# A change to a kernel

A Trainium2 kernel in raw Bass. Each change is traced through the code before it is run; then its result is given, and at the end why.

## The inputs

From the reference program:

~~~python
kernel_name = 'mk_decoder_postln_d4_seqx_r8_6f4fea'
~~~

The reference program's inputs, by name, type and shape:

~~~text
x: float32 [16, 128, 256]
ctx_2048: float32 [16, 128, 256]
mask_BxSxS2_ff0: float32 [16, 128, 128]
L0_attn_Wq: float32 [256, 2048]
L0_attn_Wk: float32 [256, 2048]
L0_attn_Wv: float32 [256, 2048]
L0_attn_Wa: float32 [256, 16]
L0_attn_ba: float32 [16]
L0_attn_Wb: float32 [256, 16]
L0_attn_bb: float32 [16]
L0_attn_Wg: float32 [256, 2048]
L0_attn_Wo: float32 [2048, 256]
L0_attn_qconv_w: float32 [2048, 1, 4]
L0_attn_qconv_b: float32 [2048]
L0_attn_kconv_w: float32 [2048, 1, 4]
L0_attn_kconv_b: float32 [2048]
L0_attn_vconv_w: float32 [2048, 1, 4]
L0_attn_vconv_b: float32 [2048]
L0_attn_ln_g: float32 [128]
L0_attn_ln_b: float32 [128]
L0_xattn_Wq: float32 [256, 256]
L0_xattn_bq: float32 [256]
L0_xattn_Wk: float32 [256, 256]
L0_xattn_bk: float32 [256]
L0_xattn_Wv: float32 [256, 256]
L0_xattn_bv: float32 [256]
L0_ffn_ln_gamma: float32 [256]
L0_ffn_ln_beta: float32 [256]
L0_ffn_spline_bases: float32 [64, 4, 16]
L0_ffn_spline_slopes: float32 [64, 4, 16]
L0_ffn_output_scale: float32 [64]
L1_attn_W_Q: float32 [16, 256, 16]
L1_attn_W_K: float32 [16, 256, 16]
L1_attn_W_V: float32 [16, 256, 16]
L1_attn_W_G: float32 [256, 256]
L1_attn_W_O: float32 [256, 256]
L1_attn_gn_weight: float32 [256]
L1_attn_gn_bias: float32 [256]
L1_xattn_wq: float32 [256, 256]
L1_xattn_bq: float32 [256]
L1_xattn_wkv: float32 [512, 256]
L1_xattn_bkv: float32 [512]
L1_xattn_wp: float32 [256, 256]
L1_xattn_bp: float32 [256]
L1_ffn_wq_gate: int32 [704, 256]
L1_ffn_s_gate: float32 [704]
L1_ffn_wq_up: int32 [704, 256]
L1_ffn_s_up: float32 [704]
L1_ffn_wq_down: int32 [256, 704]
L1_ffn_s_down: float32 [256]
L2_attn_w_q_down: float32 [192, 256]
L2_attn_q_norm_w: float32 [192]
L2_attn_w_q_up: float32 [3072, 192]
L2_attn_w_kv_down: float32 [128, 256]
L2_attn_kv_norm_w: float32 [64]
L2_attn_w_kv_up: float32 [4096, 64]
L2_attn_w_o: float32 [256, 2048]
L2_ffn_W_g: float32 [1024, 256]
L2_ffn_W_u: float32 [1024, 256]
L2_ffn_W_d: float32 [256, 1024]
L3_attn_W_in: float32 [8512, 256]
L3_attn_conv_w: float32 [4352, 1, 4]
L3_attn_conv_b: float32 [4352]
L3_attn_dt_bias: float32 [64]
L3_attn_A_log: float32 [64]
L3_attn_D_param: float32 [64]
L3_attn_norm_w: float32 [4096]
L3_attn_W_out: float32 [256, 4096]
L3_xattn_gamma: float32 []
L3_ffn_W1: float32 [1024, 256]
L3_ffn_B1: float32 [1024]
L3_ffn_W2: float32 [256, 1024]
L3_ffn_B2: float32 [256]
~~~

## The kernel

This version passes the check below. Parts that the changes do not touch are left out, as marked.

~~~python
import math
from contextlib import ExitStack
import numpy as np
import concourse.bass as bass
from concourse import mybir
F32 = mybir.dt.float32
BF16 = mybir.dt.bfloat16
I32 = mybir.dt.int32
ALU = mybir.AluOpType
ACT = mybir.ActivationFunctionType
AX = mybir.AxisListType
NB = 16
T = 128
D = 256
# ... lines 15 to 19 left out
        self.sem, self.base, self.total, self.seen = sem, base, total, 0
    def at(self, n):
        assert 0 < n <= self.total, (n, self.total)
        return self.sem, self.base + n
# ... lines 24 to 29 left out
        self.sem, self.n = sem, 0
# ... lines 31 to 34 left out
def bc(ap, n, inner=False):
    if inner:
        return ap.unsqueeze(2).broadcast_to([ap.shape[0], ap.shape[1], n])
    return ap.unsqueeze(1).broadcast_to([ap.shape[0], n, ap.shape[1]])
def g4(ap):
    return ap.rearrange("p (b t) -> p b t", b=4)
def blk(j, n=128):
    return slice(n * j, n * j + n)
class Core:
    BASE = 16512
    def __init__(self, nc, ctx, ins, out):
        self.nc, self.ctx, self.ins, self.out = nc, ctx, ins, out
        self.names, self.low, self.hole, self.spare, self.newest = 0, self.BASE, (0, 0), {}, None
        self.X = self.at("X", [128, NB, D], F32)
# ... lines 49 to 55 left out
        self.R = self.at("R", [128, 4, D], F32)
        self.st = self.at("st", [128, 4, 12], F32)
        self.rsq = self.at("rsq", [128, 16], F32)
        self.free0 = self.low
        self.ps = ctx.enter_context(nc.psum_tensor("ps", [128, 8, 512], F32))
        sem = lambda name: ctx.enter_context(nc.semaphore(name))
# ... lines 62 to 67 left out
        self.own = {e: sem("own_" + e) for e in ("scalar", "vector", "gpsimd")}
        self.room = {}
    def at(self, name, shape, dt, off=None):
        size = int(np.prod(shape[1:])) * (2 if dt == BF16 else 4)
        size = -(-size // 32) * 32
        if off is None:
            if self.low < self.hole[1] and self.low + size > self.hole[0]:
                self.low = self.hole[1]
            off, self.low = self.low, self.low + size
        self.names += 1
        assert off + size <= 229360, (name, off + size)
        return self.nc.alloc_sbuf_tensor_at(f"{name}_{self.names}", list(shape), dt, offset=off)
    def f32(self, name, *shape):
        return self.at(name, [128, *shape], F32)
# ... lines 82 to 85 left out
        sem, base = spare.pop(0) if spare else (self.ctx.enter_context(self.nc.semaphore(f"{engine}_{name}")), 0)
# ... lines 87 to 90 left out
    def bank(self, n):
        return self.ps[:, n, :]
# ... lines 93 to 138 left out
    def rsqrt(self, dve, own, x, eps, w, scale=None):
        y, v, a = w
        if scale is None:
            o = own(dve.tensor_scalar(v, x, eps, None, ALU.add))
        else:
            o = own(dve.tensor_scalar(v, x, scale, eps, ALU.mult, ALU.add))
        dve.wait_ge(own.sem, o)
        o = own(dve.tensor_scalar(y.bitcast(I32), v.bitcast(I32), 1, None, ALU.logical_shift_right))
        dve.wait_ge(own.sem, o)
        o = own(dve.tensor_scalar(y.bitcast(I32), y.bitcast(I32), -1.0, 1597463007.0, ALU.mult, ALU.add))
        for _ in range(3):
            dve.wait_ge(own.sem, o)
            o = own(dve.scalar_tensor_tensor(out=a, in0=y, scalar=-0.5, in1=y, op0=ALU.mult, op1=ALU.mult))
            dve.wait_ge(own.sem, o)
            o = own(dve.tensor_tensor(a, a, v, ALU.mult))
            dve.wait_ge(own.sem, o)
            o = own(dve.scalar_tensor_tensor(out=y, in0=a, scalar=1.5, in1=y, op0=ALU.add, op1=ALU.mult))
        return o
# ... lines 157 to 167 left out
    def moments(self, dve, own, rows, st, sw, eps):
        o = self.moments_of(dve, own, rows, st)
        dve.wait_ge(own.sem, o)
        return self.rsqrt_of(dve, own, st, sw, eps)
    def norm_vector(self, dve, own, n, g, sums, R=None):
        R = R or self.R
        o = self.moments(dve, own, [(R[:, j, :], sums[j]) for j in range(4)], self.st, self.rsq, 1e-5)
        dve.wait_ge(own.sem, o)
        self.scale_vector(dve, g, R)
    def scale_vector(self, dve, g, R):
        for j in range(4):
            x = dve.tensor_scalar(self.X[:, 4 * g + j, :], R[:, j, :], self.st[:, j, 6:7], self.rsq[:, j:j + 1],
                                  ALU.subtract, ALU.mult)
        x.then_inc(*self.xn.up)
class Stage:
    LOADS, PLACE, REST, EARLY, ASIDE = 1, 0, None, False, {}
    def __init__(self, core, n):
        self.c, self.n, self.signals, self.prev, self.next, core.newest = core, n, {}, core.newest, None, self
        if self.prev:
            self.prev.next = self
        self.ins, self.ps = core.ins, core.ps
        core.low, core.hole = core.free0 + self.PLACE, (0, 0)
# ... lines 190 to 210 left out
        for to, of in pairs:
# ... lines 212 to 215 left out
    def columns(self, pe, out, w, g):
        for j in range(2):
            t = pe.matmul(out, w[:, j, :], self.c.xT[:, j, blk(g, 512)], start=j == 0, stop=j == 1)
        return t
    def rows(self, pe, out, w, b):
        for j in range(2):
            t = pe.matmul(out, self.c.xT[:, j, blk(b)], w[:, j, :], start=j == 0, stop=j == 1)
        return t
class Delta(Stage):
# ... lines 225 to 231 left out
        self.wv, self.wg, self.wo = c.sets(6, "dwv", 2, 128), c.sets(6, "dwg", 2, 128), c.sets(6, "dwo", D)
        self.id32 = c.f32("did", 32, 32)
        at, self.first, self.batch = 0, [], []
# ... lines 235 to 284 left out
    def blocks_out(self, sp, m):
        P = 16 * self.BATCHES[m]
        sp.wait_ge(*self.sub.at(m + 1))
        if m >= 2:
            last = self.first[m - 1] - 1
# ... lines 290 to 295 left out
    def blocks_in(self, sp, v):
# ... lines 297 to 299 left out
        for k in range(4):
            of = self.TTd[m % 2, v - self.first[m], :, k, :, :].rearrange("b c t -> c b t")
            sp.dma_start(g4(self.TT[v % 4][blk(k, 32), :])[:, :, blk(k, 32)], of).then_inc(self.t_sem[v % 4], 16)
        for k in range(3):
            of = self.Td[m % 2, v - self.first[m], :, k, :, :].rearrange("b t c -> t b c")
# ... lines 305 to 318 left out
        self.G, self.O, self.L, self.GO = c.sets(2, "dG", 512), c.sets(2, "dO", 512), c.f32("dL", 512), c.f32("dGO", 512)
        self.TT, self.T, self.X = c.sets(4, "dTT", 512), c.sets(4, "dT", 4, 64), c.sets(2, "dX", 4, 64)
        self.NB, self.TB, self.TTB, self.tmp = c.f32("dNB", 32, 32), c.f32("dTB", 32, 32), c.f32("dTTB", 32, 32), c.f32("dtmp", 256)
        self.s8, self.sw = c.sets(2, "dst", 4, 8), c.sets(2, "dsw", 12)
        over = lambda name, ring, dt, off=0: c.at(name, [128, 512], dt, offs[ring] + off)
        self.A, self.B1, self.cum, self.Bt = over("dA", 13, F32), over("dB1", 13, F32, 2048), over("dcum", 12, F32), over("dBt", 12, F32, 2048)
        self.hi, self.mid, self.lo = (over("d" + n, 11, BF16, 1024 * k) for k, n in enumerate(("hi", "mid", "lo")))
# ... lines 326 to 335 left out
        self.wc, self.on, self.os, self.gt, self.ex = s("w", U), s("o", U), s("o_turned", U), s("gate", U), s("exp", U)
# ... lines 337 to 349 left out
        c, bank, room = self.c, self.c.bank, self.c.room
# ... lines 351 to 364 left out
        room[2] = room[3] = self.cummed.at(1)
        room[4] = self.cols.at(1)
        pe.wait_ge(*self.blank.at(1))
        for step, u, r, g, h in self.order():
# ... lines 369 to 471 left out
    def scalar(self, act, own):
        c, bank, small = self.c, self.c.bank, self.small
# ... lines 474 to 486 left out
        for step, u, r, g, h in self.order():
# ... lines 488 to 553 left out
            elif step == "on":
                st, sw = self.s8[s], self.sw[s]
# ... lines 556 to 568 left out
    def vector(self, dve, own):
        c, bank, col, small = self.c, self.c.bank, self.col, self.small
        scale = math.log(128.0 ** -1 / 4)
        def then(ins):
            dve.wait_ge(own.sem, own(ins))
# ... lines 574 to 615 left out
        for step, u, r, g, h in self.order():
# ... lines 617 to 637 left out
            elif step in ("s0", "s1"):
                i = int(step[1])
                dve.wait_ge(*self.sc.at(2 * u + i + 1))
                if i == 0:
                    dve.wait_ge(*self.ex.at(u + 1))
                    dve.wait_ge(*self.blank.at(1))
                    if u >= self.RING:
                        dve.wait_ge(*self.o.at(u - self.RING + 1))
                        m = self.batch[u - self.RING]
                        dve.wait_ge(self.n_sem[m % 2], 64 * sum(self.BATCHES[k] for k in range(m % 2, m + 1, 2)))
# ... lines 648 to 651 left out
            elif step == "o":
                st, sw, p = self.s8[s], self.sw[s], bank(4)
# ... lines 654 to 658 left out
                dve.scalar_tensor_tensor(out=st[:, :, 0:1].rearrange("p a b -> p (a b)"), in0=st[:, :, 6:7].rearrange("p a b -> p (a b)"),
                                         scalar=-1.0, in1=sw[:, 0:4], op0=ALU.mult, op1=ALU.mult).then_inc(*self.rs.up)
            elif step == "ot":
                dve.wait_ge(*self.os.at(u + 1))
                dve.wait_ge(*self.gt.at(u + 1))
# ... lines 664 to 675 left out
            elif step == "stats":
                dve.wait_ge(*self.summed.at(g + 1))
                last = c.moments(dve, own, [(c.R[:, j, :], 0) for j in range(4)], c.st, c.rsq, 1e-5)
            elif step == "scale":
                dve.wait_ge(own.sem, last)
                c.scale_vector(dve, g, c.R)
    def gpsimd(self, pool, own):
        def then(ins):
            pool.wait_ge(own.sem, own(ins))
# ... lines 685 to 704 left out
class SelfAttention(Stage):
# ... lines 706 to 717 left out
        self.mask, self.R = c.f32("amask", NB, T), [c.R, c.f32("aR", 4, D)]
        self.QK, self.V = c.sets(2, "aQK", 2, 2, 512), c.sets(2, "aV", 4, D)
        self.S, self.P, self.PT, self.m = c.sets(2, "aS", 4, T), c.sets(2, "aP", 4, T), c.sets(2, "aPT", 512), c.sets(2, "am", 12)
        t, s, v = ((lambda name, n, e=e: self.sig(e, name, n)) for e in ("tensor", "scalar", "vector"))
        self.qk, self.vp, self.sc, self.pt, self.o = t("qk", 16), t("v", 8), t("s", 4), t("pt", 4), t("o", 4)
        self.qkc, self.ex, self.ptc = s("qk", 16), s("exp", 4), s("pt", 4)
        self.vc, self.sm, self.mx, self.su = v("v", 8), v("s", 4), v("max", 4), v("sum", 4)
# ... lines 725 to 729 left out
    def tensor(self, pe):
        c, bank, room = self.c, self.c.bank, self.c.room
        pe.wait_ge(self.dma[0], 48)
        for step, g, s in self.order():
            if step == "qk":
                pe.wait_ge(*c.xt_ready(self.n, g))
                for i in range(4):
                    pe.wait_ge(*room[i])
                    self.columns(pe, bank(i), self.w[:, i // 2, :, blk(i % 2)], g).then_inc(*self.qk.up)
# ... lines 739 to 762 left out
            elif step == "o":
                pe.wait_ge(*self.ptc.at(g + 1))
                pe.wait_ge(*self.vc.at(2 * g + 2))
# ... lines 766 to 775 left out
    def scalar(self, act, own):
        c, bank = self.c, self.c.bank
        act.wait_ge(*c.xn.at(4 * self.n))
        act.wait_ge(self.dma[0], 48)
        for step, g, s in self.order():
            if step == "qk":
                if g >= 2:
                    act.wait_ge(*self.sc.at(g - 1))
                for i in range(4):
                    act.wait_ge(*self.qk.at(4 * g + i + 1))
# ... lines 786 to 801 left out
    def vector(self, dve, own):
        c, bank = self.c, self.c.bank
        dve.wait_ge(self.dma[0], 48)
        for step, g, s in self.order():
            m = self.m[s]
            if step == "v":
                for h in range(2):
                    dve.wait_ge(*self.vp.at(2 * g + h + 1))
                    dve.tensor_tensor(self.V[s][:, blk(h, 2), :], bank(4 + h).rearrange("p (b d) -> p b d", b=2),
                                      bc(self.bv[:, :], 2), ALU.add).then_inc(*self.vc.up)
            elif step == "s":
                dve.wait_ge(*self.sc.at(g + 1))
                dve.wait_ge(self.dma[1], 16)
                dve.scalar_tensor_tensor(out=self.S[s][:, :, :], in0=g4(bank(6)), scalar=1.0 / 16, in1=self.mask[:, blk(g, 4), :],
                                         op0=ALU.mult, op1=ALU.add).then_inc(*self.sm.up)
                dve.wait_ge(*self.sm.at(g + 1))
                dve.tensor_reduce(m[:, 0:4], self.S[s][:, :, :], AX.X, ALU.max, negate=True).then_inc(*self.mx.up)
# ... lines 819 to 831 left out
class Spline(Stage):
# ... lines 833 to 847 left out
        self.cm, self.cn, self.pen, self.ts, self.ky = (c.sets(2, "s" + n, 4, 64) for n in ("cm", "cn", "pen", "ts", "ky"))
        self.cs, self.oc, self.m = c.sets(2, "scs", 4, 8), c.sets(2, "soc", 4, 8), c.sets(2, "sm", 32)
        self.s8, self.sw = c.sets(2, "sst", 4, 8), c.sets(2, "ssw", 12)
        self.ohT, self.GT = c.sets(2, "sohT", 512), c.sets(2, "sGT", 4, 132)
# ... lines 852 to 855 left out
        self.tr, self.oht, self.gt = t("runs", 1), t("oh", 4), t("gt", 8)
        self.sgs, self.sign, self.ohc, self.gtc = s("sig", 1), s("sign", 4), s("oh", 4), s("gt", 8)
# ... lines 858 to 869 left out
    def tensor(self, pe):
        c, bank, room = self.c, self.c.bank, self.c.room
        self.before(pe)
        for step, g, s in self.order():
# ... lines 874 to 886 left out
            elif step == "grid":
                pe.wait_ge(*self.ohc.at(g + 1))
                pe.wait_ge(*self.tabs.at(1))
                for h in range(2):
# ... lines 891 to 894 left out
                    t.then_inc(*self.gt.up)
# ... lines 896 to 898 left out
    def scalar(self, act, own):
        c, bank = self.c, self.c.bank
# ... lines 901 to 903 left out
        for step, g, s in self.order():
# ... lines 905 to 910 left out
            elif step == "grid":
                for h in range(2):
                    act.wait_ge(*self.gt.at(2 * g + h + 1))
                    act.copy(self.GT[s][:, blk(h, 2), 0:131],
                             bank(3 + h)[:, 0:264].rearrange("p (b n) -> p b n", b=2)[:, :, 0:131]).then_inc(*self.gtc.up)
            elif step == "close" and g < 3:
                c.turn_scalar(act, self.n, g, (5, 6))
    def vector(self, dve, own):
        c, bank, run, BIG = self.c, self.c.bank, self.run, self.BIG
# ... lines 920 to 922 left out
        dve.tensor_reduce(self.sg[:, :], self.sl[:, :, :], AX.X, ALU.add).then_inc(*self.sums.up)
        own(dve.memset(run[:, :, :], -BIG))
        def then(ins):
            dve.wait_ge(own.sem, own(ins))
        for step, g, s in self.order():
            bs = blk(g, 4)
            XN, oh, xs, m, sw, st = self.XN[s], self.oh[:, bs, :], self.xs[:, bs, :], self.m[s], self.sw[s], self.s8[s]
            cs, oc, ky, ts, pen = self.cs[s], self.oc[s], self.ky[s], self.ts[s], self.pen[s]
            if step == "norm":
# ... lines 932 to 937 left out
                dve.tensor_tensor(XN[:, :, :], XN[:, :, :], bc(self.gb[:, 0, :], 4), ALU.mult).then_inc(*self.xg.up)
            elif step == "score":
# ... lines 940 to 950 left out
                dve.tensor_tensor(oh, ky[:, :, :], bc(m[:, 4:8], 64, True), ALU.is_equal).then_inc(*self.one.up)
# ... lines 952 to 966 left out
            elif step == "table":
                dve.wait_ge(*self.tr.at(1))
                dve.tensor_reduce(self.tab[:, 130:131], bank(0)[0:64, 0:128], AX.X, ALU.max)
                dve.tensor_reduce(self.tab[:, 129:130], bank(0)[0:64, 128:256], AX.X, ALU.max, negate=True).then_inc(*self.tabs.up)
            elif step in ("look", "close"):
                v4 = lambda a: a[:, :].rearrange("p (b j) -> p b j", j=4)
                GT, u, y, r, z, xl, bsel, ssel, dl, den, eq, prd = (
# ... lines 974 to 976 left out
            if step == "look":
                dve.wait_ge(*self.gtc.at(2 * g + 2))
# ... lines 979 to 1008 left out
    def gpsimd(self, pool, own):
        self.before(pool)
        pool.wait_ge(self.dma[0], 64)
        for step, g, s in self.order():
            if step == "norm":
                pool.wait_ge(*self.xg.at(g + 1))
                pool.tensor_tensor(self.XN[s][:, :, :], self.XN[s][:, :, :], bc(self.gb[:, 1, :], 4), ALU.add).then_inc(*self.xb.up)
            elif step == "sign":
                pool.wait_ge(*self.sign.at(g + 1))
                pool.wait_ge(*self.sgs.at(1))
                pool.tensor_tensor(self.W[s][:, :, :], self.W[s][:, :, :], bc(self.sg[:, :], 4), ALU.mult).then_inc(*self.sgn.up)
            elif step == "score":
                pool.wait_ge(*self.one.at(g + 1))
                bs = blk(g, 4)
                pool.tensor_tensor(self.PR[s][:, :, :].rearrange("p b (t j) -> p (b t) j", j=4),
                                   self.XN[s][:, :, :].rearrange("p b (t j) -> p (b t) j", j=4),
                                   bc(self.oh[:, bs, :].rearrange("p b t -> p (b t)"), 4, True), ALU.mult).then_inc(*self.pr.up)
class Retention(Stage):
    PLACE, REST, EARLY = 145440, 0, True
    ROOM = 136768
    def weights(self):
        c = self.c
        self.w, self.gn = c.f32("rw", 7, 2, D), c.f32("rgn", 2, 2)
        self.xp, self.dm = c.f32("rxp", 4, T), c.f32("rdm", 16, T)
    def load(self, sp):
        i = self.ins
        self.may_load(sp)
        pairs = [(self.w[:, :, :, :], i["r_w"].rearrange("n (c p) f -> p n c f", p=128)), (self.dm[:, :, :], i["c_decay"])]
        pairs += [(self.xp[blk(h, 64), :, :], i["c_xpos"][1::2]) for h in range(2)]
        pairs += [(self.gn[:, n, h:h + 1], i["r_gn"][0:1, n, blk(h)].rearrange("o p -> p o")) for n in range(2) for h in range(2)]
        self.fetch(sp, 0, *pairs)
    def buffers(self):
        c = self.c
        self.QT, self.KT, self.V = c.sets(2, "rQT", 2, 512), c.sets(2, "rKT", 2, 512), c.sets(2, "rV", 4, 2, D)
# ... lines 1043 to 1080 stand in the diff
        for step, u, k in self.order():
            g, j = divmod(u, 4) if step in ("s", "o", "y") else (u, 0)
            gs, s, ts = g % 2, u % 2, blk(j)
            if step == "qk":
# ... lines 1085 to 1104 stand in the diff
                room[k] = self.gk.at(2 * g + k + 1)
            elif step == "s":
                pe.wait_ge(*self.qe.at(u + 1))
                pe.wait_ge(*self.qk.at(2 * g + 2))
                for r in range(4):
                    pe.wait_ge(*room[2 + r])
                for i in range(2):
                    for r in range(4):
                        t = pe.matmul(bank(2 + r), self.KT[gs][blk(r, 32), i, ts], self.QE[s][blk(r, 32), i, :, :], start=i == 0, stop=i == 1)
                t.then_inc(*self.sc.up)
                for r in range(4):
                    room[2 + r] = self.rt.at(u + 1)
            elif step == "o":
                pe.wait_ge(*room[6])
                pe.wait_ge(*self.rt.at(u + 1))
                pe.wait_ge(*self.vc.at(2 * g + 2))
                for i in range(2):
                    for e in range(2):
                        for r in range(4):
                            t = pe.matmul(bank(6)[blk(r, 32), blk(i)], self.V[gs][:, j, e, 128 * i + 32 * r:128 * i + 32 * r + 32],
                                          self.Rt[s][:, 8 * i + 2 * r + e, :], start=e == 0, stop=e == 1)
                t.then_inc(*self.o.up)
            elif step == "y":
                pe.wait_ge(*self.yc.at(u + 1))
                for i in range(2):
                    t = pe.transpose(bank(6)[:, blk(2 + i)], self.Y[s][:, i, :], c.ident[:, :])
# ... lines 1131 to 1137 stand in the diff
                        t = pe.transpose(bank(7)[:, blk(2 * x + i)], self.Cn[gs][:, 2 * k + x, blk(i)], c.ident[:, :])
# ... lines 1139 to 1145 stand in the diff
                        t = pe.matmul(bank(7)[:, blk(x, 256)], self.GT[gs][:, i, blk(2 * k + x)], self.w[:, 6, i, :], start=i == 0, stop=i == 1)
                t.then_inc(*self.wo.up)
                room[7] = self.sm.at(2 * g + k + 1)
            elif step == "turn":
                c.turn_tensor(pe, self.n, g, (7, 0))
        for b in range(8):
            room[b] = c.xt.at(8 * self.n + 16)
    def scalar(self, act, own):
        c, bank = self.c, self.c.bank
        act.wait_ge(*c.xn.at(4 * self.n))
        act.wait_ge(self.dma[0], 128)
        pairs = lambda a: a.rearrange("p b (g e d) -> p b g e d", e=2, d=16)
        for step, u, k in self.order():
            g, j = divmod(u, 4) if step in ("qe", "o", "y") else (u, 0)
            gs, s = g % 2, u % 2
            if step == "last":
                c.turn_scalar(act, self.n - 1, u, (6, 7))
            elif step == "qe":
                act.wait_ge(*self.qk.at(2 * g + 1))
                if u >= 2:
                    act.wait_ge(*self.sc.at(u - 1))
                for e in range(4):
                    a = act.activation(self.QE[s][:, :, e, :], self.QT[gs][:, :, blk(j)], ACT.Identity, scale=self.par[:, 16 + e:17 + e])
                a.then_inc(*self.qe.up)
            elif step == "v":
                act.wait_ge(*self.vm.at(2 * g + k + 1))
                if g == 0 and k == 0:
                    act.wait_ge(*self.vz.at(1))
                if g >= 2:
# ... lines 1175 to 1186 stand in the diff
                if u >= 2:
                    act.wait_ge(*self.yt.at(u - 1))
                act.copy(self.Y[s][:, :, :], bank(6)[:, 0:256].rearrange("p (i t) -> p i t", i=2)).then_inc(*self.yc.up)
            elif step == "y":
                act.wait_ge(*self.yt.at(u + 1))
                if g >= 2 and j == 0:
                    act.wait_ge(*self.gt.at(2 * g - 2))
                    act.wait_ge(*self.nv.at(g - 1))
                act.copy(self.Cn[gs][:, j, :], bank(6)[:, 256:512])
                act.activation(self.Sq[gs][:, j, :], bank(6)[:, 256:512], ACT.Square).then_inc(*self.cn.up)
            elif step == "gt":
                act.wait_ge(*self.gt.at(2 * g + k + 1))
                if g >= 2:
                    act.wait_ge(*self.wo.at(2 * g - 2))
                p = bank(7).rearrange("p (j i t) -> p j i t", j=2, i=2)
                for i in range(2):
                    a = act.activation(self.GT[gs][:, i, blk(k, 256)].rearrange("p (j t) -> p j t", j=2), p[:, :, i, :], ACT.Identity,
                                       scale=self.gn[:, 0, i:i + 1], bias=self.gn[:, 1, i:i + 1])
                a.then_inc(*self.gtc.up)
            elif step == "turn":
                c.turn_scalar(act, self.n, g, (7, 0))
    def vector(self, dve, own):
        c, bank = self.c, self.c.bank
        dve.wait_ge(self.dma[0], 128)
        def then(ins):
            dve.wait_ge(own.sem, own(ins))
# ... lines 1213 to 1228 stand in the diff
                dve.tensor_tensor(e8(Q), p, bc(self.xp[:, 2 * k, :], 8), ALU.mult)
                then(dve.tensor_tensor(e8(self.M), p, bc(self.xp[:, 2 * k + 1, :], 8), ALU.mult))
# ... lines 1231 to 1236 stand in the diff
                    dve.wait_ge(*self.o.at(u - 1))
# ... lines 1238 to 1261 stand in the diff
            x = pool.memset(V[:, :, :, :], 0.0)
        x.then_inc(*self.vz.up)
class Cross(Stage):
    PLACE, REST, EARLY, LOADS = 109056, 0, True, 2
    def weights(self):
        c = self.c
        self.wr, self.wkv, self.b, self.bv, self.bp = c.f32("cwr", 4, D), c.f32("cwkv", 2, 512), c.f32("cb", 4), c.f32("cbv", D), c.f32("cbp", D)
        self.par, self.rp, self.ctx = c.f32("cpar", 2), c.f32("crp", 2, T), c.f32("cctx", NB, D)
    def load(self, sp):
# ... lines 1271 to 1273 left out
        self.fetch(sp, 0, (self.wr[:, 0:2, :], cp("L1_xattn_wq")), (self.wr[:, 2:4, :], cp("L1_xattn_wp")), (self.wkv[:, :, :], cp("x_wkv")),
                   (self.b[:, :], i["x_b"]), (self.bv[:, :], i["x_bv"]), (self.bp[:, :], i["x_bp"].broadcast_to([128, D])),
                   (self.par[:, :], i["c_par"]), (self.rp[:, :, :], i["c_rowpar"]))
        self.fetch(sp, 1, (self.ctx[:, :, :], i["ctx_2048"].rearrange("b t d -> t b d")))
    def buffers(self):
        c = self.c
        self.wT, self.kb, self.qb, self.row, self.ws = c.f32("xwT", 2, 512), c.f32("xkb", 2, 2), c.f32("xqb", 2, 2), c.f32("xrow", 2), c.f32("xws", 12)
        self.QE, self.KE, self.VE, self.O, self.q12 = (c.sets(2, "x" + n, *z) for n, *z in (
            ("QE", 2, 2, 512), ("KE", 2, 2, 512), ("VE", 4, 2, D), ("O", 4, D), ("q12", 12)))
        self.XB, self.XA, self.XT, self.CT, self.OT, self.V = c.f32("xXB", 4, D), c.f32("xXA", 4, D), c.f32("xXT", 2, 512), c.f32("xCT", 2, 512), c.f32("xOT", 2, 512), c.f32("xV", 4, D)
        self.E, self.Y, self.MX, self.rc = c.sets(2, "xE", 4, 4, T), c.sets(2, "xY", 3, T), c.sets(2, "xMX", 2, T), c.sets(2, "xrc", 16)
# ... lines 1285 to 1287 left out
        self.sc, self.sh, self.tr, self.o, self.yt, self.otr, self.wo = (
            t("scores", 16), t("largest", 16), t("turned", 32), t("o", 16), t("y", 16), t("ot", 8), t("wo", 4))
        self.wtc, self.ctc, self.kc, self.vk, self.xtc, self.qc = s("w", 2), s("c", 8), s("k", 8), s("v", 8), s("x", 8), s("q", 8)
        self.ex, self.yc, self.otc = s("exp", 32), s("y", 16), s("ot", 8)
        self.ready, self.wa, self.xa, self.mx, self.xs, self.on, self.oa, self.sum = (
            v("ready", 1), v("w", 1), v("x", 4), v("max", 16), v("shift", 16), v("o", 16), v("oq", 4), v("sum", 4))
        self.wq, self.xq, self.oq, self.ve, self.xb = p("w", 1), p("x", 4), p("oq", 4), p("v", 4), p("xb", 4)
    def order(self):
# ... lines 1296 to 1303 left out
        for t in range(NB + 9):
            a, b = shared(t // 4 + 1)[t % 4] if t < 12 else (None, None)
            g, k = divmod(t - 6, 4)
            late = (("oq",), ("ot",), ("wo",), ("turn",))[k] if 0 <= g < 4 else ()
# ... lines 1308 to 1322 left out
    def scales(self, dve, own, out, x, s):
        n = x.shape[1]
        am, sc, rc = s[:, 0:n], s[:, n:2 * n], s[:, 2 * n:3 * n]
        dve.wait_ge(own.sem, own(dve.tensor_reduce(am, x, AX.X, ALU.max, apply_absolute_value=True)))
# ... lines 1327 to 1331 left out
    def rounded(self, pool, own, x, s):
        n = x.shape[1]
        pool.wait_ge(own.sem, own(pool.tensor_scalar(x, x, MAGIC, 127.0, ALU.subtract, ALU.min)))
# ... lines 1335 to 1338 left out
        c, room = self.c, self.c.room
# ... lines 1340 to 1351 left out
    def tensor(self, pe):
        c, bank, room = self.c, self.c.bank, self.c.room
        self.before(pe)
        pe.wait_ge(self.dma[0], 128)
        for step, u, k in self.order():
# ... lines 1357 to 1454 left out
            elif step == "wo":
# ... lines 1456 to 1462 left out
                t.then_inc(*self.wo.up)
# ... lines 1464 to 1467 left out
    def scalar(self, act, own):
        c, bank = self.c, self.c.bank
        self.before(act)
        act.wait_ge(self.dma[0], 128)
        for step, u, k in self.order():
# ... lines 1473 to 1517 left out
            elif step == "ot":
                if g:
                    act.wait_ge(*self.wo.at(g))
# ... lines 1521 to 1523 left out
    def vector(self, dve, own):
        c, bank = self.c, self.c.bank
        self.before(dve)
        dve.wait_ge(self.dma[0], 128)
        for step, u, k in self.order():
# ... lines 1529 to 1565 left out
            elif step == "y":
# ... lines 1567 to 1574 left out
                dve.tensor_tensor(self.O[gs][:, j, :].rearrange("p (h d) -> p h d", d=16), bank(7)[:, 0:256].rearrange("p (h d) -> p h d", d=16),
                                  bc(self.rc[y][:, :], 16, True), ALU.mult).then_inc(*self.on.up)
# ... lines 1577 to 1579 left out
            elif step == "wo":
                dve.wait_ge(*self.wo.at(g + 1))
# ... lines 1582 to 1584 left out
                a.then_inc(*self.sum.up)
                dve.wait_ge(*self.sum.at(g + 1))
                c.norm_vector(dve, own, self.n, g, [0] * 4)
    def gpsimd(self, pool, own):
# ... lines 1589 to 1591 left out
        for step, u, k in self.order():
# ... lines 1593 to 1599 left out
            elif step == "v" and k == 1:
# ... lines 1601 to 1603 left out
                pool.wait_ge(own.sem, own(pool.tensor_tensor(self.V[:, :, :], self.V[:, :, :], bc(self.bv[:, :], 4), ALU.add)))
# ... lines 1605 to 1610 left out
            elif step == "oq":
                pool.wait_ge(*self.oa.at(g + 1))
                self.rounded(pool, own, self.O[gs][:, :, :], self.q12[1]).then_inc(*self.oq.up)
                if g:
                    pool.wait_ge(*self.sum.at(g))
                pool.tensor_tensor(self.XB[:, :, :], c.X[:, blk(g, 4), :], bc(self.bp[:, :], 4), ALU.add).then_inc(*self.xb.up)
class Gated(Stage):
# ... lines 1618 to 1632 left out
        self.G, self.H = c.sets(2, "fG", 512), c.sets(2, "fH", 6, 512)
        t, s, v, p = ((lambda name, n, e=e: self.sig(e, name, n)) for e in ("tensor", "scalar", "vector", "gpsimd"))
        self.pj, self.dw, self.gs, self.hs = t("proj", 48), t("down", 4), s("silu", 24), v("h", 24)
# ... lines 1636 to 1646 left out
    def tensor(self, pe):
        c, bank, room = self.c, self.c.bank, self.c.room
        for step, g, n in self.order():
            M = 128 if n < 5 else 64
            if step == "h":
                if n == 0:
                    pe.wait_ge(*c.xt_ready(self.n, g))
                for e in range(2):
# ... lines 1655 to 1658 left out
                    self.columns(pe, bank(b)[0:M, :], self.gu[:, e, :, 128 * n:128 * n + M], g).then_inc(*self.pj.up)
# ... lines 1660 to 1677 left out
    def scalar(self, act, own):
        c, bank = self.c, self.c.bank
        self.before(act)
        act.wait_ge(self.dma[0], 96)
        for step, g, n in self.order():
            M, u = 128 if n < 5 else 64, 6 * g + n
            if step == "h":
# ... lines 1685 to 1687 left out
                act.activation(self.G[u % 2][0:M, :], bank(2 * (n % 2))[0:M, :], ACT.Silu, scale=self.s[0:M, n:n + 1]).then_inc(*self.gs.up)
            elif step == "turn":
                c.turn_scalar(act, self.n, g, (6, 7))
    def vector(self, dve, own):
        c, bank = self.c, self.c.bank
# ... lines 1693 to 1696 left out
        for step, g, n in self.order():
# ... lines 1698 to 1705 left out
            elif step == "dn":
                dve.wait_ge(*self.dw.at(g + 1))
                sums = [own(dve.tensor_tensor(c.R[:, x, :], bank(4 + x // 2)[:, blk(x % 2, 256)], c.X[:, 4 * g + x, :], ALU.add))
# ... lines 1709 to 1713 left out
        def then(ins):
            pool.wait_ge(own.sem, own(ins))
# ... lines 1716 to 1719 left out
class Latent(Stage):
# ... lines 1721 to 1727 left out
        self.wo, self.cs = c.f32("lwo", 16, D), c.f32("lcs", 2, T)
# ... lines 1729 to 1748 left out
        self.up, self.sc, self.pt, self.o, self.acc = t("up", 96), t("s", 64), t("p", 64), t("o", 32), t("acc", 32)
        self.ac, self.bcs, self.sqs, self.kept = s("a", 4), s("b", 4), s("sq", 4), s("kept", 12)
        self.lat, self.ex, self.otc = s("lat", 64), s("exp", 64), s("o", 32)
        self.cn, self.rot, self.kr, self.m2, self.qa = v("cn", 4), v("rot", 8), v("kr", 4), v("m2", 32), v("qa", 64)
# ... lines 1753 to 1758 left out
        for step, g in shared(0):
# ... lines 1760 to 1773 left out
    def tensor(self, pe):
        c, bank, room = self.c, self.c.bank, self.c.room
        self.before(pe)
        pe.wait_ge(self.dma[1], 112)
        for step, g, u, e in self.order():
            s, gs, pr = u % 4, g % 2, u % 8
            if step == "a":
                n, i = divmod(g, 2)
                rows = 64 if i else 128
# ... lines 1783 to 1873 left out
    def scalar(self, act, own):
        c, bank = self.c, self.c.bank
# ... lines 1876 to 1878 left out
        for step, g, u, e in self.order():
            s, gs = u % 4, g % 2
            if step == "a":
                n, i = divmod(g, 2)
                rows = 64 if i else 128
# ... lines 1884 to 1936 left out
    def vector(self, dve, own):
        c, bank = self.c, self.c.bank
        self.before(dve)
        dve.wait_ge(self.dma[0], 48)
        def then(ins):
            dve.wait_ge(own.sem, own(ins))
        for step, g, u, e in self.order():
# ... lines 1944 to 1996 left out
            elif step == "close":
                dve.wait_ge(*self.acc.at(u + 1))
                sums = [own(dve.tensor_tensor(c.R[:, x, :], bank(x // 2)[:, blk(x % 2, 256)], c.X[:, 4 * g + x, :], ALU.add))
# ... lines 2000 to 2003 left out
        for step, g, u, e in self.order():
# ... lines 2005 to 2008 left out
class Quant(Stage):
# ... lines 2010 to 2027 left out
        self.QT = [c.at(f"qQT{i}", [128, 2, 512], BF16) for i in range(2)]
        self.HT = [c.at(f"qHT{i}", [128, 8, 128], BF16) for i in range(2)]
        self.R, self.mg = [c.f32("qR0", 4, D), c.f32("qR1", 4, D)], c.f32("qmg", 2)
# ... lines 2031 to 2034 left out
        self.wr, self.wc, self.wq = s("w_round", 2), p("w_clip", 2), s("w_cast", 2)
        self.xm, self.xr, self.xc, self.qt, self.qtc, self.xb = v("xmax", 4), s("xround", 4), v("xclip", 4), t("qt", 4), s("qt", 4), p("xb", 4)
        self.hm, self.hs, self.gl, self.mx, self.rd = t("h", 32), v("h", 32), s("gelu", 16), v("max", 16), s("round", 16)
        self.cl, self.ht, self.htc, self.om, self.sm = v("clip", 16), t("ht", 16), s("ht", 16), t("o", 16), v("sum", 8)
# ... lines 2039 to 2051 left out
        c, bank, room = self.c, self.c.bank, self.c.room
# ... lines 2053 to 2071 left out
        c, bank, room = self.c, self.c.bank, self.c.room
        for step, u, h in self.order():
# ... lines 2074 to 2126 left out
        for step, u, h in self.order():
# ... lines 2128 to 2143 left out
        c, g1, bank = self.c, self.g1, self.c.bank
        def then(ins):
            dve.wait_ge(own.sem, own(ins))
# ... lines 2147 to 2175 left out
    def vector(self, dve, own):
        c, bank = self.c, self.c.bank
        for step, u, h in self.order():
# ... lines 2179 to 2204 left out
            elif step == "norm":
                R = self.R[u % 2]
# ... lines 2207 to 2218 left out
class Channels(Stage):
# ... lines 2220 to 2240 left out
        self.R, self.P1 = [c.R, c.f32("hR", 4, D)], c.f32("hone", 2, 128)
# ... lines 2242 to 2361 left out
    def vector(self, dve, own):
# ... lines 2363 to 2372 left out
        for step, b, k in self.order():
# ... lines 2374 to 2392 left out
            elif step == "mul":
                dve.wait_ge(*self.oc.at(b + 1))
                p, q, R = self.O[y][:, 0, :], self.O[y][:, 1, :], self.R[g % 2][:, j, :]
# ... lines 2396 to 2404 left out
            elif step == "stats":
                dve.wait_ge(*self.sum.at(4 * b + 4))
                last = c.moments_of(dve, own, [(self.R[b % 2][:, i, :], 0) for i in range(4)], c.st)
            elif step == "rsqrt":
                dve.wait_ge(own.sem, last)
                last = c.rsqrt_of(dve, own, c.st, c.rsq, 1e-5)
# ... lines 2411 to 2445 left out
class Ternary(Stage):
# ... lines 2447 to 2557 left out
    def vector(self, dve, own):
        c, bank = self.c, self.c.bank
        def then(ins):
            dve.wait_ge(own.sem, own(ins))
        for step, u, h in self.order():
            g, b = divmod(u, 4)
            if step == "prep":
                if u == 0:
                    self.before(dve)
                XN, m, sw, st = self.XN[u % 2], self.m[u % 2], self.sw[u % 2], self.s8[u % 2]
# ... lines 2568 to 2599 left out
            elif step == "close":
                dve.wait_ge(*self.dw.at(4 * u + 4))
                sums = [own(dve.tensor_tensor(c.R[:, x, :], bank(6 + x // 2)[:, blk(x % 2, 256)], c.X[:, 4 * u + x, :], ALU.add))
                        for x in range(4)]
                c.norm_vector(dve, own, self.n, u, sums)
class Scan(Stage):
# ... lines 2606 to 2838 left out
    def vector(self, dve, own):
# ... lines 2840 to 2842 left out
        def then(ins):
            dve.wait_ge(own.sem, own(ins))
        def chain(n, k):
# ... lines 2846 to 2863 left out
            else:
                hi, mid, lo = r.bitcast(BF16)[:, 0:512], r.bitcast(BF16)[:, 512:1024], e.bitcast(BF16)[:, 0:512]
# ... lines 2866 to 2871 left out
        rows = c.ident[:, :].rearrange("p (r k m) -> p m r k", r=4, k=4)
# ... lines 2873 to 2879 left out
        for step, q, u, g, i in self.order():
# ... lines 2881 to 2926 left out
            elif step == "close":
                sw = self.sw
# ... lines 2929 to 2936 left out
            elif step == "stats":
                dve.wait_ge(*self.summed.at(g + 1))
                last = c.moments(dve, own, [(c.R[:, j, :], 0) for j in range(4)], c.st, c.rsq, 1e-5)
# ... lines 2940 to 3065 left out
def _layout(a):
# ... lines 3067 to 3070 left out
    rows = lambda v: np.broadcast_to(v[None, :], (128, v.shape[0]))
# ... lines 3072 to 3143 left out
~~~

## The check

Each version is built for the chip and then run in the instruction-level simulator with its race detector on. The run must end, and the outputs must be finite and agree with the reference within bounds. A version can fail by a data race, a semaphore race, a deadlock, NaN or inf, wrong values, a read of memory that it has not written, or a refusal by the build. The simulator fills memory that was never written with NaN and refuses most reads of bytes that still belong to an earlier tile.

## Change 1, to the kernel above

~~~diff
--- before.py
+++ after.py
@@ -1043,38 +1043,42 @@
         self.G, self.Cn, self.Sq, self.GT = c.sets(3, "rG", 2, 512), c.sets(2, "rCn", 4, D), c.sets(2, "rSq", 4, D), c.sets(2, "rGT", 2, 512)
         self.m, self.sw, self.par = c.sets(2, "rm", 64), c.sets(2, "rsw", 192), c.f32("rpar", 20)
         self.QE, self.Rt, self.Y = c.sets(2, "rQE", 2, 4, T), c.sets(2, "rRt", 16, T), c.sets(2, "rY", 2, T)
+        self.R = [c.R, c.f32("rR", 4, D)]
         self.M = c.at("rM", [128, 2, 512], F32, c.free0 + self.ROOM)
         t, s, v, p = ((lambda name, n, e=e: self.sig(e, name, n)) for e in ("tensor", "scalar", "vector", "gpsimd"))
         self.pj, self.vm, self.gm, self.sc, self.o, self.yt = t("qk", 8), t("v", 8), t("g", 8), t("s", 16), t("o", 16), t("y", 16)
         self.gt, self.wo = t("gt", 8), t("wo", 8)
         self.qe, self.vc, self.gk, self.yc, self.cn, self.gtc = s("qe", 16), s("v", 8), s("g", 8), s("y", 16), s("c", 16), s("gt", 8)
-        self.wc, self.qk, self.rt, self.nv, self.gated, self.sm = v("wv", 1), v("qk", 8), v("r", 16), v("norm", 4), v("gated", 4), v("sum", 8)
+        self.wc, self.qk, self.rt, self.nv, self.gated, self.sm = v("wv", 1), v("qk", 8), v("r", 16), v("norm", 5), v("gated", 8), v("sum", 8)
         self.vz = p("v_zero", 1)
     def order(self):
         def shared(g):
             return (("qk", g, 0),), (("qk", g, 1),), (("v", g, 0), ("v", g, 1)), (("g", g, 0), ("g", g, 1))
-        early = {7: (("gt", 0),), 8: (("gated", 0),), 9: (("sum", 0), ("wo", 1))}
-        late = {6: (("norm", 0),), 7: (("gt", 1),), 8: (("wo", 0),), 9: (("sum", 1),), 11: (("close", 0),), 12: (("turn", 0),)}
+        def of(t, steps):
+            for step, h, k, last in steps:
+                for g in range(4):
+                    if t == 4 * g + (last if g == 3 else k):
+                        yield step, g, h
+        first = (("sum", 0, 10, 7), ("gated", 0, 9, 6), ("gated", 1, 9, 8), ("scale", 0, 12, 9))
+        mid = (("wo", 1, 10, 8), ("gt", 1, 8, 7))
+        late = (("sum", 1, 10, 8), ("norm", 0, 6, 4), ("norm", 1, 6, 6), ("gt", 0, 7, 5), ("wo", 0, 9, 6), ("stats", 0, 11, 8), ("turn", 0, 12, 9))
         yield "qk", 0, 0
         yield "last", 3, 0
         for steps in shared(0)[1:]:
             yield from steps
-        for t in range(25):
+        for t in range(22):
             if t < 16:
                 yield "qe", t, 0
+            yield from of(t, first)
             if t < 12:
                 yield from shared(t // 4 + 1)[t % 4]
-            for k, steps in early.items():
-                if t >= k and (t - k) % 4 == 0 and (t - k) // 4 < 4:
-                    for step, h in steps:
-                        yield step, (t - k) // 4, h
+            yield from of(t, mid)
             for step, u in (("o", t - 2), ("s", t - 1), ("y", t - 2)):
                 if 0 <= u < 16:
                     yield step, u, 0
-            for k, steps in late.items():
-                if t >= k and (t - k) % 4 == 0 and (t - k) // 4 < 4:
-                    for step, h in steps:
-                        yield step, (t - k) // 4, h
+            yield from of(t, late)
+    def place(self, g, v, k):
+        return (4 if v else 2 * k) if g == 0 else 0
     def tensor(self, pe):
         c, bank, room = self.c, self.c.bank, self.c.room
         pe.wait_ge(self.dma[0], 128)
@@ -1085,20 +1089,22 @@
                 if k == 0:
                     pe.wait_ge(*c.xt_ready(self.n, g))
                 for i in range(2):
-                    pe.wait_ge(*room[i])
-                    x = self.columns(pe, bank(i), self.w[:, 2 * k, :, i::2], g)
+                    n = self.place(g, 0, k) + i
+                    pe.wait_ge(*room[n])
+                    x = self.columns(pe, bank(n), self.w[:, 2 * k, :, i::2], g)
+                    room[n] = self.qk.at(2 * g + k + 1)
                 x.then_inc(*self.pj.up)
-                room[0] = room[1] = self.qk.at(2 * g + k + 1)
             elif step == "last":
                 c.turn_tensor(pe, self.n - 1, u, (6, 7))
             elif step == "v":
                 if g == 0:
                     pe.wait_ge(*self.wc.at(1))
-                pe.wait_ge(*room[k])
+                n = self.place(g, 1, 0) + k
+                pe.wait_ge(*room[n])
                 for x in range(2):
-                    t = self.rows(pe, bank(k)[:, blk(x, 256)], self.w[:, 4, :, :], 4 * g + 2 * k + x)
+                    t = self.rows(pe, bank(n)[:, blk(x, 256)], self.w[:, 4, :, :], 4 * g + 2 * k + x)
                 t.then_inc(*self.vm.up)
-                room[k] = self.vc.at(2 * g + k + 1)
+                room[n] = self.vc.at(2 * g + k + 1)
             elif step == "g":
                 pe.wait_ge(*room[k])
                 self.columns(pe, bank(k), self.w[:, 5, :, blk(k)], g).then_inc(*self.gm.up)
@@ -1131,7 +1137,7 @@
                 t.then_inc(*self.yt.up)
                 room[6] = self.cn.at(u + 1)
             elif step == "gt":
-                pe.wait_ge(*self.nv.at(g + 1))
+                pe.wait_ge(*self.nv.at(g + 1 + (g == 3 and k)))
                 pe.wait_ge(*room[7])
                 for x in range(2):
                     for i in range(2):
@@ -1139,7 +1145,7 @@
                 t.then_inc(*self.gt.up)
                 room[7] = self.gtc.at(2 * g + k + 1)
             elif step == "wo":
-                pe.wait_ge(*self.gated.at(g + 1))
+                pe.wait_ge(*self.gated.at(2 * g + k + 1))
                 pe.wait_ge(*room[7])
                 for x in range(2):
                     for i in range(2):
@@ -1175,12 +1181,12 @@
                     act.wait_ge(*self.o.at(4 * g - 4))
                 for e in range(2):
                     a = act.copy(pairs(self.V[gs][:, blk(k, 2), e, :])[:, :, :, e, :],
-                                 pairs(bank(k).rearrange("p (b f) -> p b f", b=2))[:, :, :, e, :])
+                                 pairs(bank(self.place(g, 1, 0) + k).rearrange("p (b f) -> p b f", b=2))[:, :, :, e, :])
                 a.then_inc(*self.vc.up)
             elif step == "g":
                 act.wait_ge(*self.gm.at(2 * g + k + 1))
                 if g >= 3:
-                    act.wait_ge(*self.gated.at(g - 2))
+                    act.wait_ge(*self.gated.at(2 * g - 4))
                 act.activation(self.G[g % 3][:, k, :], bank(k), ACT.Silu).then_inc(*self.gk.up)
             elif step == "o":
                 act.wait_ge(*self.o.at(u + 1))
@@ -1213,16 +1219,13 @@
         par, wv = self.par, self.w[:, 4, :, :].rearrange("p c (h d) -> p (c h) d", d=16)
         then(dve.tensor_reduce(par[:, 0:16], c.ident[:, :].rearrange("p (a b) -> p a b", b=8), AX.X, ALU.add))
         dve.tensor_reduce(par[:, 16:20], par[:, 0:16].rearrange("p (a e) -> p e a", e=4), AX.X, ALU.add)
-        then(dve.tensor_reduce(self.m[0][:, 0:32], wv, AX.X, ALU.add))
-        then(dve.tensor_scalar(self.m[0][:, 0:32], self.m[0][:, 0:32], 1.0 / 16, None, ALU.mult))
-        dve.tensor_tensor(wv, wv, bc(self.m[0][:, 0:32], 16, True), ALU.subtract).then_inc(*self.wc.up)
         for step, u, k in self.order():
             g = u // 4 if step == "s" else u
-            gs, s, m, sw, Cn, R = g % 2, u % 2, self.m[g % 2], self.sw[g % 2], self.Cn[g % 2], c.R
+            gs, s, m, sw, Cn, R = g % 2, u % 2, self.m[g % 2], self.sw[g % 2], self.Cn[g % 2], self.R[g % 2]
             h16 = lambda a: a.rearrange("p b (h d) -> p (b h) d", d=16)
             if step == "qk":
                 dve.wait_ge(*self.pj.at(2 * g + k + 1))
-                Q, p = (self.KT if k else self.QT)[gs], self.ps[:, 0:2, :].rearrange("p e (b t) -> p (e b) t", t=T)
+                Q, p = (self.KT if k else self.QT)[gs], self.ps[:, blk(self.place(g, 0, k) // 2, 2), :].rearrange("p e (b t) -> p (e b) t", t=T)
                 e8 = lambda a: a[:, :, :].rearrange("p e (b t) -> p (e b) t", t=T)
                 if g >= 2:
                     dve.wait_ge(*(self.sc if k else self.qe).at(4 * g - 4))
@@ -1231,6 +1234,10 @@
                 dve.tensor_tensor(Q[:, 0, :], Q[:, 0, :], self.M[:, 1, :], ALU.subtract)
                 dve.tensor_tensor(Q[:, 1, :], Q[:, 1, :], self.M[:, 0, :], ALU.add).then_inc(*self.qk.up)
                 dve.wait_ge(*self.qk.at(2 * g + k + 1))
+                if g == 0 and k == 0:
+                    then(dve.tensor_reduce(self.m[0][:, 0:32], wv, AX.X, ALU.add))
+                    then(dve.tensor_scalar(self.m[0][:, 0:32], self.m[0][:, 0:32], 1.0 / 16, None, ALU.mult))
+                    dve.tensor_tensor(wv, wv, bc(self.m[0][:, 0:32], 16, True), ALU.subtract).then_inc(*self.wc.up)
             elif step == "s":
                 dve.wait_ge(*self.sc.at(u + 1))
                 if u >= 2:
@@ -1238,24 +1245,32 @@
                 for r in range(4):
                     x = dve.tensor_tensor(self.Rt[s][:, blk(r, 4), :], g4(bank(2 + r)), self.dm[:, blk(r, 4), :], ALU.mult)
                 x.then_inc(*self.rt.up)
-            elif step == "norm":
-                dve.wait_ge(*self.cn.at(4 * g + 4))
-                then(dve.tensor_reduce(m[:, 0:64], h16(self.Sq[gs]), AX.X, ALU.add))
-                o = c.rsqrt(dve, own, m[:, 0:64], 1e-5, [sw[:, blk(i, 64)] for i in range(3)], scale=1.0 / 16)
+            elif step == "norm" and (g == 3 or k):
+                rows, n = (blk(k, 2), 32) if g == 3 else (slice(0, 4), 64)
+                dve.wait_ge(*self.cn.at(4 * g + 2 * k + 2))
+                then(dve.tensor_reduce(m[:, 0:n], h16(self.Sq[gs][:, rows, :]), AX.X, ALU.add))
+                o = c.rsqrt(dve, own, m[:, 0:n], 1e-5, [sw[:, blk(i, 64)][:, 0:n] for i in range(3)], scale=1.0 / 16)
                 dve.wait_ge(own.sem, o)
-                dve.tensor_tensor(h16(Cn[:, :, :]), h16(Cn[:, :, :]), bc(sw[:, 0:64], 16, True), ALU.mult).then_inc(*self.nv.up)
+                x = h16(Cn[:, rows, :])
+                dve.tensor_tensor(x, x, bc(sw[:, 0:n], 16, True), ALU.mult).then_inc(*self.nv.up)
+                if g == 3 and k == 0:
+                    dve.wait_ge(*self.nv.at(4))
             elif step == "gated":
-                dve.wait_ge(*self.gtc.at(2 * g + 2))
+                dve.wait_ge(*self.gtc.at(2 * g + k + 1))
                 dve.wait_ge(*self.gk.at(2 * g + 2))
-                dve.tensor_tensor(self.GT[gs][:, :, :], self.GT[gs][:, :, :], self.G[g % 3][:, :, :], ALU.mult).then_inc(*self.gated.up)
+                x = self.GT[gs][:, :, blk(k, 256)]
+                dve.tensor_tensor(x, x, self.G[g % 3][:, :, blk(k, 256)], ALU.mult).then_inc(*self.gated.up)
             elif step == "sum":
                 dve.wait_ge(*self.wo.at(2 * g + k + 1))
                 x = dve.tensor_tensor(R[:, blk(k, 2), :], bank(7).rearrange("p (b d) -> p b d", b=2), c.X[:, 4 * g + 2 * k:4 * g + 2 * k + 2, :],
                                       ALU.add)
                 x.then_inc(*self.sm.up)
-            elif step == "close":
+            elif step == "stats":
                 dve.wait_ge(*self.sm.at(2 * g + 2))
-                c.norm_vector(dve, own, self.n, g, [0] * 4)
+                last = c.moments(dve, own, [(R[:, i, :], 0) for i in range(4)], c.st, c.rsq, 1e-5)
+            elif step == "scale":
+                dve.wait_ge(own.sem, last)
+                c.scale_vector(dve, g, R)
     def gpsimd(self, pool, own):
         pool.wait_ge(*self.c.xn.at(4 * self.n))
         for V in self.V:
~~~

### Trace

1. Hunks in order.
 - `buffers`: `self.R = [c.R, c.f32("rR", 4, D)]`, 4096 B more. `nv` goes from 4 to 5, `gated` from 4 to 8.
 - `order`: new offsets, 22 trips, with `close` split into `stats` and `scale`.
 - `place`: PSUM banks for group 0.
 - `tensor`: qk and v banks, the `room` entries, and the nv and gated waits.
 - `scalar`: the v bank and the gated wait.
 - `vector`: centring of `wv` moved behind qk(0,0); norm and gated split; R doubled.

2. Space. From `free0`: QT 8192, KT 8192, V 16384, G 12288, Cn, Sq and GT 24576, m 512, sw 1536, par 96, QE 8192, Rt 16384, Y 2048. That makes 98400, and rR ends at 102496. Cross, which may load early, starts its weights at 109056; they take 4096+4096+32+1024+1024+32+1024+16384 = 27712 and end at 136768. That is `ROOM`, where `rM` takes 4096 up to 140864, below 145440. So rR touches neither early weights nor `rM`, and the top of the layout has not moved.

3. Does a neighbouring stage touch rR's bytes? The first write is sum(1,0) at t=14, far behind ACT's `xn.at(4 * self.n)`, whose products DVE has already consumed. The last read is scale(3), which raises xn. Cross calls `self.before(...)` on ACT, DVE and PE; its body is left out, and Retention's lower buffers lean on the same boundary.

4. Trips of each step for g=0,1,2 and then 3.
 - first: sum0 10,14,18,19; gated0 9,13,17,18; gated1 9,13,17,20; scale 12,16,20,21.
 - mid: wo1 10,14,18,20; gt1 8,12,16,19.
 - late: sum1 10,14,18,20; norm0 acts at 16 only; norm1 6,10,14,18; gt0 7,11,15,17; wo0 9,13,17,18; stats 11,15,19,20; turn 12,16,20,21.
 All fit `range(22)`, and each signal rises in the sequence its `at` numbers assume.

5. Signal totals. nv: g=0,1,2 give 1,2,3 and g=3 gives 4,5; total 5. `nv.at(g + 1 + (g == 3 and k))` asks 4 for gt(3,0) and 5 for gt(3,1). gated: two per group, total 8, and `at(2*g+k+1)` matches. ACT's G reuse happens only at g=3: `gated.at(2 * g - 4)` = 2, both halves of group 0, at t=9, while g(3,·) is issued at t=11.

6. First trips with the new banks. PE qk(0,0) writes banks 0,1, qk(0,1) banks 2,3, v(0,0) bank 4, v(0,1) bank 5. DVE reads `blk(place//2, 2)`, which is 0:2 for k=0 and 2:4 for k=1. ACT reads bank 4+k. For g>0 all return to 0 and 1. Can s(0) overwrite banks 2 to 5 too soon? It waits `room[2 + r]`, now qk.at(2), qk.at(2), vc.at(1) and vc.at(2). Each covers the actual reader. Step g(0,k) waits room[k] = qk.at(1). No bank is left unguarded.

7. Entry values of room[2..5] come from the previous stage and are not printed. The old `s` waited on them as well, but at t=1; the new waits come after `last`. PE `last` turns the previous stage's group 3, and ACT has then passed xn.at(4n), so even waits on those turns are met by earlier ACT work.

8. Moved centring: could PE and DVE wait in a circle? PE qk(0,0) needs no wc; DVE meets pj 1, finishes qk and then centres; PE v(0,0) waits `wc.at(1)`. No cycle. Only v reads w[:,4]. m[0] is first needed by norm at t=6. par[:,16:20] is written before the op that raises qk 1, which ACT's qe waits for; the Trainium skill calls VectorE's queue strict FIFO, and the later completion covers the earlier write.

9. Bank 7, a middle stretch. t=9 wo0(0) waits gated 1 and gtc 2. t=10: DVE sum0 sees wo 1, PE wo1 waits sm 1, sum1 sees wo 2. t=11 gt0(1) waits sm 2 and nv 2, both from late t=10. t=12 gt1(1) waits gtc 3, and turn(0) then takes banks 7 and 0 behind gtc 4 and the gk of group 3. Every wait points to an earlier position.

10. Bank 7, the end. t=16 gt1(2), turn(1). t=17 gt0(3) waits nv 4 (norm0 at t=16), then wo0(2) waits gtc 7. t=18: sum0(2), gated0(3), wo1(2) on sm 5, sum1(2), norm1(3), wo0(3) on sm 6 and gated 7. t=19: sum0(3) on wo 7, gt1(3) on sm 7 and nv 5. t=20: gated1(3) on gtc 8, wo1(3) on gated 8, sum1(3), stats(3), turn(2) on sm 8. No cycle appears here either.

11. Split norm. norm(3,0) waits cn 14, from y(13) at t=15; norm(3,1) waits cn 16, from t=17. Rows 0:2 and 2:4 of Cn and Sq are disjoint, so ACT's y(14) and y(15) beside norm(3,0) share no bytes. x is [128,32,16] and the broadcast of sw[:,0:32] has the same shape. `nv.at(4)` holds the second half until the first half's product has read sw. ACT's reuse asks nv.at(g-1), giving 1 and 2, unaffected by the split.

12. Gated halves. G[:, feature, time] and GT[:, i, time] are both cut at time blk(k,256); wo reads blk(2k+x), inside that half. ACT's gt(3,1) writes columns 256:512, and PE's wo(3,0) reads 0:256. GT reuse waits wo 2 and wo 4, raised at t=10 and t=14, before t=15 and t=17.

13. R, st and `last`. sum(2,0) at t=18 writes R[0] after scale(0) at t=12. sum(3,0) at t=19 writes R[1] after scale(1) at t=16, while R[0] still awaits scale(2). stats(2) t=19, scale(2) early t=20, stats(3) late t=20, scale(3) t=21: st and rsq are rewritten only after their readers. Between scale(2) and the first write of stats(3) stands the wait for sm 8, raised by a DVE op behind scale(2) in the same FIFO. Each scale waits `own.sem, last`.

14. Weighing. Counts, banks and halves agree, and the order is common to all engines with backward waits only. The riskiest new access is s(0) writing banks 2 to 5 after group 0's projections; `room[n] = self.qk.at(...)` and `room[n] = self.vc.at(...)` close it. What remains is the unseen `before` and the reuse of st. The forecast is a pass.

Verdict before the run: it passes the check (chance of passing: 88 in 100).

### Result

The version passed the check. It also gave the right result on a Trainium2 chip.

## Why change 1 passed

A near version failed with a data race:

~~~text
RaceCondition: Single-core race (core 0)
READ(R_9_57) without proper synchronization with prior op WRITE(R_9_57) which is DVE instruction #3338, but this READ is only synchronized with DVE instructions through #3336.
Prior Instruction I-38015 : DVE TensorTensor wait:S[tensor_Delta_ot]>=71 out=[dt.float32@R_9_57_set:[[1024, 128], [1, 512]]] in=[dt.float32@ps_set+3584:[[4096, 128], [1, 512]], dt.float32@X_1_49_set+3072:[[4096, 128], [1, 512]]] op=AluOpType.add  update:S[vector_Delta_cum]++1
Current Instruction I-38017 : DVE BNStats wait:S[vector_Delta_cum]>=15 out=[dt.float32@st_10_58_set:[[48, 128], [1, 6]]] in=[dt.float32@R_9_57_set:[[1024, 128], [1, 256]]]  update:S[own_vector]++1
~~~

From that version to this one:

~~~diff
--- before.py
+++ after.py
@@ -1044,4 +1044,5 @@
         self.m, self.sw, self.par = c.sets(2, "rm", 64), c.sets(2, "rsw", 192), c.f32("rpar", 20)
         self.QE, self.Rt, self.Y = c.sets(2, "rQE", 2, 4, T), c.sets(2, "rRt", 16, T), c.sets(2, "rY", 2, T)
+        self.R = [c.R, c.f32("rR", 4, D)]
         self.M = c.at("rM", [128, 2, 512], F32, c.free0 + self.ROOM)
         t, s, v, p = ((lambda name, n, e=e: self.sig(e, name, n)) for e in ("tensor", "scalar", "vector", "gpsimd"))
@@ -1221,5 +1222,5 @@
         for step, u, k in self.order():
             g = u // 4 if step == "s" else u
-            gs, s, m, sw, Cn, R = g % 2, u % 2, self.m[g % 2], self.sw[g % 2], self.Cn[g % 2], c.R
+            gs, s, m, sw, Cn, R = g % 2, u % 2, self.m[g % 2], self.sw[g % 2], self.Cn[g % 2], self.R[g % 2]
             h16 = lambda a: a.rearrange("p b (h d) -> p (b h) d", d=16)
             if step == "qk":
~~~

The weakest place is the end of the new order. `("sum", 0, 10, 7)` puts sum(3,0) in `first` of t=19. `("stats", 0, 11, 8)` puts stats(2) in `late` of the same trip, and scale(2) comes at t=20. So group 3 writes its sums before group 2's have been read.

`self.R = [c.R, c.f32("rR", 4, D)]` with `self.R[g % 2]` separates them: sum(3,0) writes R[1] while stats(2) reads R[0]. R[1]'s earlier reader, scale(1), stands at t=16. R[0] is rewritten at t=18, after scale(0) at t=12.

The near version had only `c.R`. The message's write takes bank 7 (`ps_set+3584`) and X row 12 (`+3072`), so it is sum(3,0), filling R rows 0 and 1. The BNStats read of row 0 waits for 15. As stats(2) waits for the sixth sum, the base is likely 9, and sum(3,0) likely makes 16. That wait therefore does not cover it, as the message says.

The rule comes from the code and the message: a buffer must not be refilled before its last reader. An added wait would only let BNStats read group 3's data. The chip would likely give finite wrong values there (not run).

The trace in hindsight. The forecast was right. Step 13 decided it: "sum(3,0) at t=19 writes R[1] after scale(1) at t=16, while R[0] still awaits scale(2)". Its list shows stats(2) at t=19 too, but does not say that sum(3,0) precedes it within that trip. Step 14 names the bank reuse by s(0) as riskiest, whereas the near version broke on R. The sums 98400, 102496, 136768 and 140864 recount, as do the trips of step 4. Step 3 rests on the left-out `before`. Step 7 rests on unprinted `room` entries, and steps 9 and 10 on `turn_tensor`, whose body is left out. The pass settles those doubts for the simulator, and the chip's right result supports them there.

To carry over. When a new order splits one closing step into statistics and scaling and moves the next group's sums earlier, list writer and readers of each shared buffer inside every trip, the shortened last group above all, and check that the ring is deep enough.
